# A change to a kernel

A Trainium2 kernel in Tile for eight cores. Each change is traced through the code before it is run; then its result is given, and at the end why.

## The inputs

From the reference program:

~~~python
kernel_name = 'mk_adaln_d1_jaxref_r8_2e1930'
~~~

The reference program's inputs, by name, type and shape, before any split over the cores:

~~~text
L0_attn_hidden_states: bfloat16 [16, 256, 128]
L0_attn_in_proj_w: bfloat16 [512, 128]
L0_attn_conv_w: bfloat16 [256, 32, 4]
L0_attn_conv_b: bfloat16 [256]
L0_attn_ln_g: bfloat16 [256]
L0_attn_ln_b: bfloat16 [256]
L0_attn_fc_w: bfloat16 [128, 256]
L0_attn_fc_b: bfloat16 [128]
L0_attn_cproj_w: bfloat16 [256, 128]
L0_attn_cproj_b: bfloat16 [256]
L0_attn_out_w: bfloat16 [128, 256]
L0_ffn_slot_query: bfloat16 [1, 16, 128]
L0_ffn_d_Wq: bfloat16 [128, 128]
L0_ffn_d_Wk: bfloat16 [128, 128]
L0_ffn_d_Wv: bfloat16 [128, 128]
L0_ffn_d_Wo: bfloat16 [128, 128]
L0_ffn_d_bq: bfloat16 [128]
L0_ffn_d_bk: bfloat16 [128]
L0_ffn_d_bv: bfloat16 [128]
L0_ffn_d_bo: bfloat16 [128]
L0_ffn_c_Wq: bfloat16 [128, 128]
L0_ffn_c_Wk: bfloat16 [128, 128]
L0_ffn_c_Wv: bfloat16 [128, 128]
L0_ffn_c_Wo: bfloat16 [128, 128]
L0_ffn_c_bq: bfloat16 [128]
L0_ffn_c_bk: bfloat16 [128]
L0_ffn_c_bv: bfloat16 [128]
L0_ffn_c_bo: bfloat16 [128]
L0_ffn_e_ln_g: bfloat16 [16, 128]
L0_ffn_e_ln_b: bfloat16 [16, 128]
L0_ffn_e_W1: bfloat16 [16, 128, 512]
L0_ffn_e_b1: bfloat16 [16, 512]
L0_ffn_e_Wg: bfloat16 [16, 128, 512]
L0_ffn_e_bg: bfloat16 [16, 512]
L0_ffn_e_W2: bfloat16 [16, 512, 128]
L0_ffn_e_b2: bfloat16 [16, 128]
L0_c: bfloat16 [16, 128]
L0_wmod: bfloat16 [128, 768]
~~~

## The kernel

This version passes the check below.

~~~python
import numpy as np
from concourse import mybir
from concourse.libnrt import PhysicalAddress, get_dma_mask_from_physical, logical_to_physical_core_id
AX = ("core_a", "core_b", "hbm")
BF = mybir.dt.bfloat16
H = mybir.dt.float16
F32 = mybir.dt.float32
ALU = mybir.AluOpType
ACT = mybir.ActivationFunctionType
X = mybir.AxisListType.X
GROUPS = [list(range(8))]
EPS = 1e-5
QS = float(1.0 / np.sqrt(8.0))
def input_shard_spec():
    return {
        "L0_attn_hidden_states": (AX, None, None),
        "L0_c": (AX, None),
        "L0_ffn_e_W1": (AX, None, None),
        "L0_ffn_e_Wg": (AX, None, None),
        "L0_ffn_e_W2": (AX, None, None),
        "L0_ffn_e_b1": (AX, None),
        "L0_ffn_e_bg": (AX, None),
        "L0_ffn_e_b2": (AX, None),
        "L0_ffn_e_ln_b": (AX, None),
    }
def _constants():
    p = np.arange(128)
    cd = np.eye(128) - 1.0 / 256
    hd = p // 8
    mask8 = (p[:, None] // 16 == (np.arange(64) // 8)[None, :])
    dmask = np.stack([(h * 8 + p[:, None] // 16 == hd[None, :]) for h in range(2)], 1).reshape(128, 256)
    maskh = (hd[:, None] == np.arange(16)[None, :])
    sel = (p[:, None] % 16 == np.arange(16)[None, :])
    r17 = np.zeros((128, 32))
    for q in range(16):
        r17[q, 2 * q:2 * q + 2] = 1
    r17[16, :] = 1
    return np.concatenate([cd, dmask, mask8, maskh, sel, r17], 1).astype(np.float16)
def kernel(tc, ins, outs):
    nc = tc.nc
    with tc.sbuf_pool(name="sb", bufs=1) as sb, tc.psum_pool(name="px", bufs=1) as px, tc.psum_pool(name="ps", bufs=6) as psp:
        with tc.manual_schedule():
            ob = _body(tc, ins, sb, px, psp)
        _gather(tc, outs[0], ob, sb)
def _gather(tc, out, ob, sb):
    nc = tc.nc
    E = mybir.EngineType
    ov = out[:].rearrange("(r b) (p i) d -> b p r (i d)", b=2, i=2)
    oa = [sb.tile([128, 8, 256], BF, name=f"oa{b}") for b in range(2)]
    split = [[(1, 4), (4, 8)], [(1, 4), (4, 6), (6, 8)]]
    with tc.collective(replica_groups=GROUPS, shared_outs=[o[:] for o in oa], sems=5) as cc:
        sem = {(b, r): cc.sems[b * len(split[0]) + k] for b in range(2) for k, (lo, hi) in enumerate(split[b]) for r in range(lo, hi)}
        for arm in tc.SwitchCoreId([E.Pool, E.SP], n=128):
            r = arm.logical % 8
            phys = [logical_to_physical_core_id(arm.logical - r + k, arm.node_id_4) for k in range(8)]
            pa = PhysicalAddress.from_phys(phys[0])
            for b in range(2):
                if r:
                    cc.remote_dma(oa[b][:, r, :], ob[b][:], remote_sem=sem[b, r], pid=pa.pnc, routing_id=pa.rid,
                                  dma_engine_mask=get_dma_mask_from_physical(int(arm) % 128, phys[0]))
                    continue
                if b == 0:
                    cc.wait_entry_barrier(synchronizes=[])
                nc.sync.dma_start(out=ov[b][:, 0, :], in_=ob[b][:])
                for lo, hi in split[b]:
                    n = sum(bin(get_dma_mask_from_physical(phys[k] % 128, phys[0])).count("1") for k in range(lo, hi))
                    cc.wait_inc(sem[b, lo], n, acquire=[oa[b][:, lo:hi, :]])
                    nc.sync.dma_start(out=ov[b][:, lo:hi, :], in_=oa[b][:, lo:hi, :])
def _body(tc, ins, sb, px, psp):
    nc = tc.nc
    I = lambda k: ins["L0_" + k]
    t_rest = nc.inline_tensor(_constants(), name="crest")
    V, S, P, T = nc.vector, nc.scalar, nc.gpsimd, nc.tensor
    def bc(ap, axis, n):
        a = ap.unsqueeze(axis)
        shp = list(a.shape)
        shp[axis] = n
        return a.to_broadcast(shp)
    def t(shape, dt=H, name=None):
        return sb.tile(shape, dt, name=name)
    def ps(shape, dt=F32, name=None):
        return psp.tile(shape, dt, name=name, tag="ps")
    def group(mms, last_stop=True):
        for n, (o, l, r) in enumerate(mms):
            T.matmul(o, l, r, start=n == 0, stop=last_stop and n == len(mms) - 1, skip_group_check=True)
    def fill(n, into=None):
        w = ps([128, 2, 128], name="warm") if into is None else into
        for k in range(n):
            T.matmul(w[:], ones[:], bc(ones[:], 1, 2), start=True, stop=True)
    xs = t([128, 2, 2, 128], BF, name="xs")
    cr = t([128, 512], H, name="cr")
    cw = t([128, 2, 32, 4], BF, name="cw")
    wil = t([32, 8, 128], BF, name="wil")
    wig = t([128, 2, 128], BF, name="wig")
    cs = t([2, 128], BF, name="cs")
    wm = t([128, 768], BF, name="wm")
    fcw = t([128, 256], BF, name="fcw")
    oww = t([128, 256], BF, name="oww")
    cpw = t([128, 2, 128], BF, name="cpw")
    va = t([10, 128], BF, name="va")
    vb = t([22, 128], BF, name="vb")
    sq17 = t([17, 128], BF, name="sq17")
    dwq, dwk, dwv, dwo = (t([128, 128], BF, name="d" + n) for n in ("wq", "wk", "wv", "wo"))
    cwq, cwk, cwv, cwo = (t([128, 128], BF, name="c" + n) for n in ("wq", "wk", "wv", "wo"))
    w1 = t([128, 2, 512], BF, name="w1")
    wg = t([128, 2, 512], BF, name="wg")
    w2 = t([128, 2, 4, 128], BF, name="w2")
    bcol = t([128, 2, 2, 4], BF, name="bcol")
    b2r = t([1, 256], BF, name="b2r")
    ident_t = t([128, 128], name="ident")
    identb = t([128, 128], BF, name="identb")
    ones = t([128, 128], name="ones")
    co = t([128, 128], name="co")
    o128 = t([128, 128], name="o128")
    i256 = t([128, 1], name="i256")
    mh = t([128, 4], F32, name="mh")
    epst = t([128, 1], F32, name="epst")
    ht = t([128, 2, 260], name="ht")
    vd = [t([128, 2, 2, 65], name=f"vd{b}") for b in range(2)]
    mm = [t([128, 2, 128], name=f"mm{b}") for b in range(2)]
    vx = [t([128, 2, 128], name=f"vx{b}") for b in range(2)]
    row = lambda ap: ap.unsqueeze(0)
    sy, sa = nc.sync, nc.scalar
    sy.dma_start(out=xs[:], in_=I("attn_hidden_states")[:].rearrange("b (p i) d -> p b i d", i=2))
    sa.dma_start(out=cs[:], in_=I("c")[:])
    S.preload_act_table(ACT.Silu)
    sy.dma_start(out=cw[:], in_=I("attn_conv_w")[:].rearrange("(c p) i k -> p c i k", p=128))
    sy.dma_start(out=wm[:], in_=I("wmod")[:])
    sy.dma_start(out=wig[:], in_=I("attn_in_proj_w")[256:512, :].rearrange("(c p) d -> p c d", p=128))
    sy.dma_start(out=wil[:], in_=I("attn_in_proj_w")[0:256, :].rearrange("(a p) d -> p a d", p=32))
    sy.dma_start(out=fcw[:], in_=I("attn_fc_w")[:])
    sy.dma_start(out=cr[:], in_=t_rest[:])
    sy.dma_start(out=oww[:], in_=I("attn_out_w")[:])
    sy.dma_start(out=va[6:7, :], in_=row(I("attn_fc_b")[:]))
    sy.dma_start(out=cpw[:], in_=I("attn_cproj_w")[:].rearrange("(c p) h -> p c h", p=128))
    sy.dma_start(out=sq17[0:16, :], in_=I("ffn_slot_query")[0])
    sy.dma_start(out=dwq[:], in_=I("ffn_d_Wq")[:])
    sy.dma_start(out=dwk[:], in_=I("ffn_d_Wk")[:])
    sy.dma_start(out=dwo[:], in_=I("ffn_d_Wo")[:])
    sy.dma_start(out=vb[0:1, :], in_=row(I("ffn_d_bv")[:]))
    sy.dma_start(out=vb[1:2, :], in_=row(I("ffn_c_bq")[:]))
    sy.dma_start(out=vb[2:3, :], in_=row(I("ffn_c_bv")[:]))
    sy.dma_start(out=vb[3:4, :], in_=row(I("ffn_c_bo")[:]))
    sy.dma_start(out=vb[4:20, :], in_=I("ffn_e_ln_g")[:])
    sy.dma_start(out=vb[20:22, :], in_=I("ffn_e_ln_b")[:])
    sy.dma_start(out=sq17[16:17, :], in_=row(I("ffn_d_bo")[:]))
    sy.dma_start(out=dwv[:], in_=I("ffn_d_Wv")[:])
    sy.dma_start(out=w1[:], in_=I("ffn_e_W1")[:].rearrange("e d f -> d e f"))
    sy.dma_start(out=wg[:], in_=I("ffn_e_Wg")[:].rearrange("e d f -> d e f"))
    sy.dma_start(out=bcol[:, 0], in_=I("ffn_e_b1")[:].rearrange("e (q c) -> q e c", c=4))
    sy.dma_start(out=bcol[:, 1], in_=I("ffn_e_bg")[:].rearrange("e (q c) -> q e c", c=4))
    sy.dma_start(out=cwq[:], in_=I("ffn_c_Wq")[:])
    sy.dma_start(out=cwo[:], in_=I("ffn_c_Wo")[:])
    sy.dma_start(out=b2r[:], in_=row(I("ffn_e_b2")[:].rearrange("e f -> (e f)")))
    sy.dma_start(out=w2[:], in_=I("ffn_e_W2")[:].rearrange("e (p c) d -> p e c d", c=4))
    sy.dma_start(out=cwk[:], in_=I("ffn_c_Wk")[:])
    sy.dma_start(out=cwv[:], in_=I("ffn_c_Wv")[:])
    P.memset(ident_t[:], 0.0)
    P.affine_select(out=ident_t[:], in_=ident_t[:], pattern=[[-1, 128]], compare_op=ALU.not_equal, fill=1.0, base=0, channel_multiplier=1)
    P.dma_start(out=va[0:2, :], in_=I("attn_conv_b")[:].rearrange("(c p) -> c p", p=128))
    P.dma_start(out=va[2:4, :], in_=I("attn_ln_g")[:].rearrange("(c p) -> c p", p=128))
    P.dma_start(out=va[4:6, :], in_=I("attn_ln_b")[:].rearrange("(c p) -> c p", p=128))
    P.dma_start(out=va[9:10, :], in_=row(I("ffn_d_bq")[:]))
    P.dma_start(out=va[7:9, :], in_=I("attn_cproj_b")[:].rearrange("(c p) -> c p", p=128))
    ident = ident_t[:]
    idb = identb[:]
    cd = cr[:, 0:128]
    dmask = cr[:, 128:384].rearrange("p (h d) -> p h d", h=2)
    mask8 = cr[:, 384:448]
    maskh = cr[:, 448:464]
    sel = cr[:, 464:480]
    r17 = cr[0:17, 480:512]
    V.memset(ones[:], 1.0)
    V.memset(mh[:], -0.5)
    V.memset(ht[:, :, 0:3], 0.0)
    V.memset(i256[:], 1.0 / 256)
    V.memset(epst[:], EPS)
    V.tensor_copy(identb[:], ident)
    V.memset(co[:], -1.0 / 256)
    V.memset(o128[:], 1.0 / 128)
    for b in range(2):
        V.memset(vd[b][:, :, :, 64:65], 1.0)
        V.memset(mm[b][:], 0.0)
        V.memset(vx[b][:], 0.0)
    fill(10)
    xf = xs[:].rearrange("p b i d -> p (b i) d")
    st1 = t([128, 4, 6], F32, name="st1")
    mv1 = t([128, 4, 2], F32, name="mv1")
    ve1 = t([128, 4], F32, name="ve1")
    rs1 = t([128, 4], F32, name="rs1")
    xn = t([128, 4, 128], name="xn")
    sc = t([128, 2], F32, name="sc")
    s3 = t([128, 3, 2], BF, name="s3")
    sr1 = t([128, 2], F32, name="sr1")
    sr2 = t([128, 2], F32, name="sr2")
    pc = ps([128, 2], BF, name="pc")
    T.transpose(pc[:], cs[:], idb[0:2, 0:2])
    fill(2)
    S.activation(sc[:], pc[:], ACT.Silu)
    V.bn_stats(out=st1[:, 0, :], in_=xf[:, 0, :])
    V.bn_stats(out=st1[:, 1, :], in_=xf[:, 1, :])
    V.bn_aggr(out=mv1[:, 0, :], in_=st1[:, 0, :])
    V.bn_aggr(out=mv1[:, 1, :], in_=st1[:, 1, :])
    V.bn_stats(out=st1[:, 2, :], in_=xf[:, 2, :])
    V.tensor_scalar(ve1[:, 0:2], mv1[:, 0:2, 1], EPS, None, ALU.add)
    P.tensor_tensor(rs1[:, 0:2], ve1[:, 0:2], mh[:, 0:2], ALU.pow)
    V.bn_stats(out=st1[:, 3, :], in_=xf[:, 3, :])
    V.tensor_copy(s3[:, 0, :], sc[:])
    V.bn_aggr(out=mv1[:, 2, :], in_=st1[:, 2, :])
    V.tensor_tensor(sr1[:], sc[:], s3[:, 0, :], ALU.subtract)
    V.bn_aggr(out=mv1[:, 3, :], in_=st1[:, 3, :])
    V.tensor_copy(s3[:, 1, :], sr1[:])
    V.tensor_scalar(ve1[:, 2:4], mv1[:, 2:4, 1], EPS, None, ALU.add)
    V.tensor_tensor(sr2[:], sr1[:], s3[:, 1, :], ALU.subtract)
    P.tensor_tensor(rs1[:, 2:4], ve1[:, 2:4], mh[:, 0:2], ALU.pow)
    V.tensor_copy(s3[:, 2, :], sr2[:])
    cwT = t([32, 2, 4, 128], BF, name="cwT")
    wf = t([128, 2, 4, 128], name="wf")
    wgt = t([128, 2, 128], name="wgt")
    for c in range(2):
        pcw = ps([32, 4, 128], BF, name="pcw")
        for k in range(4):
            T.transpose(pcw[:, k, :], cw[:, c, :, k], idb)
        S.copy(cwT[:, c], pcw[:])
    pgw = ps([128, 2, 128], BF, name="pgw")
    pm = ps([128, 6, 3, 2], name="pm")
    for n, j in enumerate((1, 4)):
        T.matmul(pm[:, j, 0, :], ones[0:1, :], ones[0:1, 0:2], start=n == 0, stop=False, skip_group_check=True)
    for c in range(2):
        T.transpose(pgw[:, c, :], wig[:, c, :], idb)
    S.copy(wgt[:], pgw[:])
    for j in range(6):
        T.matmul(pm[:, j].rearrange("p k b -> p (k b)"), wm[:, j * 128:(j + 1) * 128], s3[:].rearrange("p k b -> p (k b)"), start=False, stop=j == 5, skip_group_check=True)
    def fuse(c):
        pwf = ps([128, 4, 128], name="pwf")
        for g in range(4):
            T.matmul(pwf[:, :, 32 * g:32 * g + 32], wil[:, 4 * c + g, :], cwT[:, c, :, 32 * g:32 * g + 32], start=True, stop=True)
        S.copy(wf[:, c], pwf[:])
    mod = t([128, 6, 2], F32, name="mod")
    def xnorm(j):
        V.tensor_scalar(xn[:, j, :], xf[:, j, :], mv1[:, j, 0:1], rs1[:, j:j + 1], ALU.subtract, ALU.mult)
    def hT(b):
        pt = ps([128, 2, 128], H, name="pt")
        for i in range(2):
            T.transpose(pt[:, i, :], xn[:, 2 * b + i, :], ident)
        V.tensor_scalar(ht[:, b, 3:259].rearrange("p (q i) -> p i q", i=2), pt[:], mod[:, 1, b:b + 1], mod[:, 0, b:b + 1], ALU.mult, ALU.add)
    vaf = t([128, 10], F32, name="vaf")
    vab = t([128, 10], name="vab")
    ga_a = t([128, 2, 2], F32, name="ga_a")
    ga_s = t([128, 2, 2], F32, name="ga_s")
    gg = t([128, 2, 2], F32, name="gg")
    hs = [t([128, 2, 256], name=f"hs{b}") for b in range(2)]
    hq = [t([128, 2, 256], BF, name=f"hq{b}") for b in range(2)]
    sg = [t([128, 2, 256], name=f"sg{b}") for b in range(2)]
    pcv = {}
    def gates(b):
        pg = px.tile([128, 2, 256], F32, name=f"pg{b}", tag=f"X{b}")
        for c in range(2):
            T.matmul(pg[:, c, :], wgt[:, c, :], ht[:, b, 3:259], start=True, stop=True)
        return pg
    def silu(b, pg):
        for c in range(2):
            S.activation(sg[b][:, c, :], pg[:, c, :], ACT.Silu)
    def conv(b, c, taps=range(4)):
        p = pcv[b, c] = pcv.get((b, c)) or ps([128, 256], name="pcv")
        for k in taps:
            T.matmul(p[:], wf[:, c, k, :], ht[:, b, k:k + 256], start=k == 0, stop=k == 3)
    def gate(b, c):
        V.scalar_tensor_tensor(hs[b][:, c, :], pcv[b, c][:], vaf[:, c:c + 1], sg[b][:, c, :], ALU.add, ALU.mult)
    owt = t([128, 2, 2, 128], name="owt")
    fcg = t([128, 2, 128], name="fcg")
    fcp = t([128, 2, 128], name="fcp")
    fct = t([128, 2, 128], name="fct")
    dg = t([128, 2, 2, 128], name="dg")
    pst = [[None, None], [None, None]]
    msq = [t([128, 2], F32, name=f"msq{b}") for b in range(2)]
    ve = [t([128, 2], F32, name=f"ve{b}") for b in range(2)]
    rs = [t([128, 2], name=f"rs{b}") for b in range(2)]
    fcs = [t([128, 256], F32, name=f"fcs{b}") for b in range(2)]
    pf = [None, None]
    def moment(b, k):
        src = (hq, hs)[k]
        p = ps([128, 2], name="pst")
        for i in range(2):
            for c in range(2):
                T.matmul(p[:, i:i + 1], src[b][:, c, i::2], i256[:], start=c == 0, stop=c == 1)
        pst[b][k] = p
    def square(b, c):
        V.tensor_tensor(hq[b][:, c, :], hs[b][:, c, :], hs[b][:, c, :], ALU.mult)
    xnorm(0)
    xnorm(1)
    P.tensor_scalar(xn[:, 3, :], xf[:, 3, :], mv1[:, 3, 0:1], rs1[:, 3:4], ALU.subtract, ALU.mult)
    V.tensor_reduce(mod[:], pm[:].rearrange("p j k b -> p j b k"), X, ALU.add)
    xnorm(2)
    hT(0)
    fuse(0)
    fuse(1)
    pva = ps([128, 10], BF, name="pva")
    T.transpose(pva[:], va[:], idb[0:10, 0:10])
    pfc = ps([128, 2, 128], BF, name="pfc")
    for c in range(2):
        T.transpose(pfc[:, c, :], fcw[:, c * 128:(c + 1) * 128], idb)
    V.tensor_copy(vaf[:], pva[:])
    V.tensor_copy(fcp[:], pfc[:])
    for c in range(2):
        P.tensor_tensor(fcg[:, c, :], fcp[:, c, :], vaf[:, 2 + c:3 + c].to_broadcast([128, 128]), ALU.mult)
    V.tensor_scalar(ga_s[:], mod[:, 2::3, :], 0.0, -0.5, ALU.is_ge, ALU.add)
    V.tensor_copy(vab[:], pva[:])
    pg0 = gates(0)
    silu(0, pg0)
    hT(1)
    V.scalar_tensor_tensor(ga_a[:], ga_s[:], 4.0, mod[:, 2::3, :], ALU.mult, ALU.mult)
    conv(0, 0)
    conv(0, 1)
    pg1 = gates(1)
    conv(1, 0)
    gate(0, 0)
    V.scalar_tensor_tensor(gg[:], ga_a[:], 0.5, ga_s[:], ALU.max, ALU.mult)
    P.tensor_tensor(dg[:, 0], bc(ident, 1, 2), bc(gg[:, 0, :], 2, 128), ALU.mult)
    P.tensor_tensor(dg[:, 1], bc(ident, 1, 2), bc(gg[:, 1, :], 2, 128), ALU.mult)
    S.activation(sg[1][:, 0, :], pg1[:, 0, :], ACT.Silu)
    S.square(hq[0][:, 0, :], hs[0][:, 0, :])
    S.activation(sg[1][:, 1, :], pg1[:, 1, :], ACT.Silu)
    gate(0, 1)
    square(0, 1)
    pfw = ps([128, 2, 128], name="pfw")
    for c in range(2):
        T.matmul(pfw[:, c, :], cd if c == 0 else co[:], fcg[:, 0, :], start=True, stop=False)
        T.matmul(pfw[:, c, :], co[:] if c == 0 else cd, fcg[:, 1, :], start=False, stop=True)
    moment(0, 1)
    conv(1, 1, (0, 1))
    S.square(msq[0][:], pst[0][1][:])
    S.copy(fct[:], pfw[:])
    moment(0, 0)
    conv(1, 1, (2, 3))
    gate(1, 0)
    S.square(hq[1][:, 0, :], hs[1][:, 0, :])
    pow_ = px.tile([128, 2, 256], F32, name="pow_", tag="X0")
    for c in range(2):
        T.matmul(pow_[:, c, :], oww[:, c * 128:(c + 1) * 128], dg[:, 0].rearrange("p b o -> p (b o)"), start=True, stop=True)
    S.copy(owt[:, 1].rearrange("p b o -> p (b o)"), pow_[:, 1, :])
    def var(b):
        V.scalar_tensor_tensor(ve[b][:], pst[b][0][:], EPS, msq[b][:], ALU.add, ALU.subtract)
        P.tensor_tensor(rs[b][:], ve[b][:], mh[:, 0:2], ALU.pow)
    def fcmm(b):
        pf[b] = ps([128, 256], name="pf")
        for c in range(2):
            T.matmul(pf[b][:], fct[:, c, :], hs[b][:, c, :], start=c == 0, stop=c == 1)
    wco = t([128, 2, 128], name="wco")
    var(0)
    gate(1, 1)
    square(1, 1)
    V.tensor_copy(owt[:, 0].rearrange("p b o -> p (b o)"), pow_[:, 0, :])
    sm = t([128, 2], F32, name="sm")
    dwoc = t([128, 128], name="dwoc")
    sqc = t([17, 128], name="sqc")
    ff = [t([128, 256], name=f"ff{b}") for b in range(2)]
    sf = [t([128, 256], name=f"sf{b}") for b in range(2)]
    prbs = [None, None]
    def rowscale_mm(b):
        prb = prbs[b] = ps([128, 2, 128], name="prb")
        for i in range(2):
            T.matmul(prb[:, i, :], rs[b][:, i:i + 1].to_broadcast([128, 128]), ident, start=True, stop=True)
    def rowscale(b):
        prb = prbs[b]
        V.tensor_tensor(ff[b][:].rearrange("p (q i) -> p i q", i=2), prb[:], fcs[b][:].rearrange("p (q i) -> p i q", i=2), ALU.mult)
    def silu_ff(b):
        S.activation(sf[b][:], ff[b][:], ACT.Silu, bias=fcb[:])
    Xp = [None, None]
    def xid(b):
        Xp[b] = px.tile([128, 2, 128], F32, name=f"X{b}", tag=f"X{b}")
        T.matmul(Xp[b][:].rearrange("p i d -> p (i d)"), ident, xs[:, b].rearrange("p i d -> p (i d)"), start=True, stop=False, skip_group_check=True)
    def xbase(b, c):
        T.matmul(Xp[b][:], vab[:, 7 + c:8 + c].to_broadcast([128, 128]), bc(owt[:, c, b, :], 1, 2), start=False, stop=False, skip_group_check=True)
        for i in range(2):
            T.matmul(Xp[b][:, i, :], hs[b][:, c, i::2], owt[:, c, b, :], start=False, stop=False, skip_group_check=True)
    def xadd(b):
        for i in range(2):
            T.matmul(Xp[b][:, i, :], sf[b][:, i::2], wco[:, b, :], start=False, stop=True, skip_group_check=True)
    vbf = t([128, 22], F32, name="vbf")
    vbb = t([128, 22], name="vbb")
    sqt = t([128, 16], name="sqt")
    wkt = t([128, 128], name="wkt")
    qh = t([128, 16], name="qh")
    qx = t([128, 16, 16], name="qx")
    qk = t([128, 256], name="qk")
    bqs = t([128, 1], F32, name="bqs")
    fcmm(0)
    S.copy(fcs[0][:], pf[0][:])
    psq = ps([128, 144], BF, name="psq")
    T.transpose(psq[:, 0:16], sq17[0:16, :], idb[0:16, 0:16])
    xid(1)
    moment(1, 1)
    pfb = ps([128, 1], name="pfb")
    for c in range(2):
        T.matmul(pfb[:], fcp[:, c, :], vab[:, 4 + c:5 + c], start=c == 0, stop=c == 1)
    T.transpose(psq[:, 16:144], dwk[:], idb)
    S.square(msq[1][:], pst[1][1][:])
    S.copy(sqt[:], psq[:, 0:16])
    fcb = t([128, 1], F32, name="fcb")
    V.tensor_tensor(fcb[:], pfb[:], vaf[:, 6:7], ALU.add)
    moment(1, 0)
    rowscale_mm(0)
    var(1)
    rowscale(0)
    fcmm(1)
    S.copy(fcs[1][:], pf[1][:])
    pco = ps([128, 256], name="pco")
    for c in range(2):
        T.matmul(pco[:], cpw[:, c, :], owt[:, c].rearrange("p b o -> p (b o)"), start=c == 0, stop=c == 1)
    pqh = ps([128, 16], name="pqh")
    T.matmul(pqh[:], dwq[:], sqt[:], start=True, stop=True)
    V.tensor_copy(wco[:].rearrange("p b o -> p (b o)"), pco[:])
    silu_ff(0)
    S.copy(wkt[:], psq[:, 16:144])
    V.tensor_scalar(qh[:], pqh[:], vaf[:, 9:10], QS, ALU.add, ALU.mult)
    P.tensor_tensor(qx[:], bc(qh[:], 1, 16), bc(maskh, 2, 16), ALU.mult)
    xid(0)
    xbase(0, 0)
    xbase(0, 1)
    V.tensor_reduce(sm[:, 0:1], dwo[:], X, ALU.add)
    V.tensor_copy(sm[:, 1:2], fcs[1][:, 0:1])
    rowscale_mm(1)
    rowscale(1)
    xadd(0)
    silu_ff(1)
    pvb = ps([128, 22], BF, name="pvb")
    T.transpose(pvb[:], vb[:], idb[0:22, 0:22])
    S.copy(vbb[:], pvb[:])
    S.copy(vbf[:], pvb[:])
    xbase(1, 0)
    xbase(1, 1)
    pqk = ps([128, 256], name="pqk")
    T.matmul(pqk[:], wkt[:], qx[:].rearrange("p h q -> p (h q)"), start=True, stop=True)
    xadd(1)
    h2 = t([128, 2, 256], name="h2")
    st2 = [t([128, 2, 6], F32, name=f"st2{b}") for b in range(2)]
    mv2 = [t([128, 2, 2], F32, name=f"mv2{b}") for b in range(2)]
    ve2 = [t([128, 2], F32, name=f"ve2{b}") for b in range(2)]
    rs2 = [t([128, 2], F32, name=f"rs2{b}") for b in range(2)]
    nmn = t([128, 2, 2], F32, name="nmn")
    xc2 = t([128, 2, 2, 128], name="xc2")
    xn2 = [t([128, 2, 128], name=f"xn2{b}") for b in range(2)]
    def ln2_stats(b):
        for i in range(2):
            V.bn_stats(out=st2[b][:, i, :], in_=Xp[b][:, i, :])
        for i in range(2):
            V.bn_aggr(out=mv2[b][:, i, :], in_=st2[b][:, i, :])
    def ln2_T(b):
        pt = ps([128, 2, 128], H, name="pt2")
        for i in range(2):
            T.transpose(pt[:, i, :], xn2[b][:, i, :], ident)
        V.tensor_scalar(h2[:, b, :], pt[:].rearrange("p i q -> p (i q)"), mod[:, 4, b:b + 1], mod[:, 3, b:b + 1], ALU.mult, ALU.add)
    w1v = w1[:].rearrange("p e (q c) -> p e c q", c=4)
    wgv = wg[:].rearrange("p e (q c) -> p e c q", c=4)
    pwb = ps([128, 2, 2, 4], name="pwb")
    for k, wv in enumerate((w1v, wgv)):
        for e in range(2):
            for c in range(4):
                T.matmul(pwb[:, e, k, c:c + 1], wv[:, e, c, :], vbb[:, 20 + e:21 + e], start=True, stop=True)
    bsum = t([128, 2, 2, 4], name="bsum")
    def ln2_scale(b):
        V.tensor_scalar(ve2[b][:], mv2[b][:, :, 1], EPS, None, ALU.add)
        V.tensor_scalar(nmn[:, b, :], mv2[b][:, :, 0], -1.0, None, ALU.mult)
        P.tensor_tensor(rs2[b][:], ve2[b][:], mh[:, 0:2], ALU.pow)
        for i in range(2):
            S.activation(xc2[:, b, i, :], Xp[b][:, i, :], ACT.Identity, bias=nmn[:, b, i:i + 1])
    ln2_stats(0)
    ln2_scale(0)
    S.copy(qk[:], pqk[:])
    fill(6)
    def ln2_norm(b, i):
        V.tensor_scalar(xn2[b][:, i, :], xc2[:, b, i, :], rs2[b][:, i:i + 1], None, ALU.mult)
    ln2_stats(1)
    ln2_norm(0, 0)
    ln2_scale(1)
    S.preload_act_table_set("natural_log_exp_and_others")
    ln2_norm(0, 1)
    V.tensor_tensor(bsum[:], pwb[:], bcol[:].rearrange("p k e c -> p e k c"), ALU.add)
    ln2_T(0)
    ln2_norm(1, 0)
    ln2_norm(1, 1)
    nm = [t([128, 2], BF, name=f"nm{b}") for b in range(2)]
    et = [t([128, 2, 256], name=f"et{b}") for b in range(2)]
    rd = [t([128, 2], F32, name=f"rd{b}") for b in range(2)]
    sr = [t([128, 2, 16], name=f"sr{b}") for b in range(2)]
    qt = t([128, 2, 256], name="qt")
    pS = {}
    pST = {}
    half = lambda i: slice(128 * i, 128 * i + 128)
    def scores(b, h):
        pS[b, h] = ps([128, 256], name="pS")
        T.matmul(pS[b, h][:], qk[:, half(h)], h2[:, b, :], start=True, stop=True)
    def smax(b, h):
        V.tensor_reduce(nm[b][:, h:h + 1], pS[b, h][:], X, ALU.max, negate=True)
    def scoresT(b, h):
        pST[b, h] = ps([128, 2, 128], name="pST")
        group([(pST[b, h][:, i, :], h2[:, b, half(i)], qk[:, half(h)]) for i in range(2)], last_stop=False)
    def values(b, copy):
        pv = ps([128, 2, 128], name="pv")
        for i in range(2):
            T.matmul(pv[:, i, :], h2[:, b, i * 128:(i + 1) * 128], dwv[:], start=True, stop=True)
        copy(vd[b][:, :, :, 0:64], pv[:].rearrange("p i (h d) -> p i h d", h=2))
    def probs(b, h):
        T.matmul(pST[b, h][:], nm[b][:, h:h + 1].to_broadcast([128, 128]), bc(ident, 1, 2), start=False, stop=True, skip_group_check=True)
        S.activation(et[b][:, :, half(h)], pST[b, h][:], ACT.Exp)
    def pool_out(b):
        pn = ps([128, 2, 66], name="pn")
        for h in range(2):
            for i in range(2):
                T.matmul(pn[:, h, 0:65], et[b][:, i, h * 128:(h + 1) * 128], vd[b][:, i, h, :], start=i == 0, stop=i == 1)
        V.reciprocal(rd[b][:], pn[:, :, 64])
        V.tensor_tensor(mm[b][:].rearrange("p h (a d) -> p (h a) d", a=2)[:, ::3, :], pn[:, :, 0:64], bc(mask8, 1, 2), ALU.mult)
        V.tensor_tensor(sr[b][:], bc(sel, 1, 2), bc(rd[b][:], 2, 16), ALU.mult)
    def pool_fin(b):
        for h in range(2):
            T.matmul(pot[:, b, :], mm[b][:, h, :], sr[b][:, h, :], start=h == 0, stop=h == 1)
    def queries(b):
        pq = ps([128, 256], name="pq")
        T.matmul(pq[:], cwq[:], h2[:, b, :], start=True, stop=True)
        S.activation(qt[:, b, :], pq[:], ACT.Identity, bias=bqs[:], scale=QS)
    scores(0, 0)
    scores(0, 1)
    smax(0, 0)
    ln2_T(1)
    values(0, S.copy)
    scoresT(0, 0)
    scoresT(0, 1)
    probs(0, 0)
    smax(0, 1)
    scores(1, 0)
    scores(1, 1)
    V.tensor_scalar(sm[:, 0:1], sm[:, 0:1], 1.0 / 128, None, ALU.mult)
    V.tensor_scalar(bqs[:], vbf[:, 1:2], QS, None, ALU.mult)
    smax(1, 0)
    smax(1, 1)
    V.tensor_scalar(dwoc[:], dwo[:], sm[:, 0:1], None, ALU.subtract)
    probs(0, 1)
    scoresT(1, 0)
    scoresT(1, 1)
    V.tensor_reduce(sm[0:17, 1:2], sq17[:], X, ALU.add)
    values(1, V.tensor_copy)
    V.tensor_scalar(sm[0:17, 1:2], sm[0:17, 1:2], 1.0 / 128, None, ALU.mult)
    probs(1, 0)
    probs(1, 1)
    pool_out(0)
    queries(0)
    queries(1)
    fill(1)
    pool_out(1)
    V.tensor_scalar(sqc[:], sq17[:], sm[0:17, 1:2], None, ALU.subtract)
    pot = ps([128, 2, 16], name="pot")
    pool_fin(0)
    pool_fin(1)
    fill(2)
    ot = t([128, 16, 2], name="ot")
    V.tensor_scalar(ot[:].rearrange("p q b -> p b q"), pot[:], vbf[:, 0:1], None, ALU.add)
    otf = ot[:].rearrange("p q b -> p (q b)")
    poc = ps([128, 32], name="poc")
    T.matmul(poc[:], sqc[:], r17, start=True, stop=False)
    T.matmul(poc[:], dwoc[:], otf, start=False, stop=True)
    oq = t([128, 32], name="oq")
    S.square(oq[:], poc[:])
    po = ps([128, 32], name="po")
    T.matmul(po[:], sq17[:], r17, start=True, stop=False)
    T.matmul(po[:], dwo[:], otf, start=False, stop=True)
    pocg = t([128, 16, 2], F32, name="pocg")
    V.tensor_tensor(pocg[:], poc[:].rearrange("p (q b) -> p q b", b=2), bc(vbf[:, 4:20], 2, 2), ALU.mult)
    fill(1)
    pov = ps([128, 32], name="pov")
    T.matmul(pov[:], o128[:], oq[:], start=True, stop=True)
    lnv = t([128, 32], F32, name="lnv")
    ors = t([128, 32], F32, name="ors")
    S.activation(lnv[:], pov[:], ACT.Ln, bias=epst[:])
    S.activation(ors[:], lnv[:], ACT.Exp, scale=-0.5)
    ohs = t([128, 8, 4], name="ohs")
    V.tensor_tensor(ohs[:].rearrange("p s f -> p (s f)"), pocg[:].rearrange("p q b -> p (q b)"), ors[:], ALU.mult)
    S.preload_act_table(ACT.Silu)
    xin = t([128, 8, 4], name="xin")
    with tc.collective(replica_groups=GROUPS, shared_outs=[xin[:]], sems=1) as cc:
        (recv,) = cc.sems
        n = cc.remote_dma_broadcast_einops(xin[:], ohs[:], remote_sem=recv, rearrange="R p S f -> S p R f")
        cc.wait_inc(recv, n, acquire=[xin[:]])
    osb = t([128, 32], name="osb")
    V.tensor_copy(osb[:], po[:])
    pug = [ps([128, 2, 4, 16], name=f"pug{e}") for e in range(2)]
    for e in range(2):
        T.matmul(pug[e][:].rearrange("p k c n -> p (k c) n"), ident, bc(bsum[:, e].rearrange("p k c -> p (k c)"), 2, 16), start=True, stop=False, skip_group_check=True)
    py = ps([128, 2, 16], name="py")
    group([(py[:, e, :], b2r[0:1, e * 128:(e + 1) * 128], ones[0:1, 0:16]) for e in range(2)], last_stop=False)
    pct = ps([128, 128], BF, name="pct")
    T.transpose(pct[:], cwo[:], idb)
    cwt = t([128, 128], name="cwt")
    V.tensor_copy(cwt[:], pct[:])
    fill(5)
    pwo = ps([128, 256], name="pwo")
    T.matmul(pwo[:], cwt[:], dg[:, 1].rearrange("p b o -> p (b o)"), start=True, stop=True)
    fill(2)
    wog = t([128, 2, 128], name="wog")
    V.tensor_copy(wog[:].rearrange("p b o -> p (b o)"), pwo[:])
    orp = t([128, 2, 8, 16], name="orp")
    yrp = t([128, 2, 8, 16], name="yrp")
    V.tensor_copy(orp[:], bc(osb[:].rearrange("p (q b) -> p b q", b=2), 2, 8))
    su = [t([128, 2, 64], name=f"su{e}") for e in range(2)]
    ug = [t([128, 4, 16], name=f"ug{e}") for e in range(2)]
    for e in range(2):
        for k, wv in ((0, w1v), (1, wgv)):
            for c in range(4):
                T.matmul(pug[e][:, k, c, :].rearrange("p (r b) -> p r b", b=2), wv[:, e, c, :], xin[:, :, 2 * e:2 * e + 2], start=False, stop=(k, c) == (1, 3), skip_group_check=True)
        S.activation(su[e][:].rearrange("p k f -> p (k f)"), pug[e][:].rearrange("p k c n -> p (k c n)"), ACT.Silu)
        V.tensor_tensor(ug[e][:].rearrange("p c n -> p (c n)"), su[e][:, 0, :], su[e][:, 1, :], ALU.mult)
    fill(2)
    for e in range(2):
        for c in range(4):
            T.matmul(py[:, e, :], w2[:, e, c, :], ug[e][:, c, :], start=False, stop=(e, c) == (1, 3), skip_group_check=True)
    ys = t([128, 8, 4], name="ys")
    V.tensor_copy(ys[:].rearrange("p s (e b) -> p e s b", b=2), py[:].rearrange("p e (s b) -> p e s b", b=2))
    S.preload_act_table_set("natural_log_exp_and_others")
    yb = t([128, 8, 4], name="yb")
    with tc.collective(replica_groups=GROUPS, shared_outs=[yb[:]], sems=1) as cc:
        (recv,) = cc.sems
        n = cc.remote_dma_broadcast_einops(yb[:], ys[:], remote_sem=recv, rearrange="R p S f -> S p R f")
        cc.wait_inc(recv, n, acquire=[yb[:]])
    for b in range(2):
        T.matmul(Xp[b][:], vbb[:, 2:3].to_broadcast([128, 128]), bc(wog[:, b, :], 1, 2), start=False, stop=False, skip_group_check=True)
        T.matmul(Xp[b][:], vbb[:, 3:4].to_broadcast([128, 128]), bc(dg[:, 1, b, :], 1, 2), start=False, stop=False, skip_group_check=True)
    fill(2)
    pk = ps([128, 16, 2], name="pk")
    T.matmul(pk[:].rearrange("p k b -> p (k b)"), cwk[:], osb[:], start=True, stop=False)
    T.matmul(pk[:].rearrange("p k b -> p (k b)"), cwk[:], yb[:].rearrange("p s f -> p (s f)"), start=False, stop=True)
    kx = [t([128, 16, 16], name=f"kx{b}") for b in range(2)]
    kxf = [k[:].rearrange("p h k -> p (h k)") for k in kx]
    nx = [t([128, 2, 16], BF, name=f"nx{b}") for b in range(2)]
    nxx = [t([128, 2, 16, 16], BF, name=f"nxx{b}") for b in range(2)]
    ec = [t([128, 2, 256], BF, name=f"ec{b}") for b in range(2)]
    pC = [None, None]
    pCT = {}
    def keys(b):
        V.tensor_tensor(kx[b][:], bc(pk[:, :, b], 1, 16), bc(maskh, 2, 16), ALU.mult)
        for i in range(2):
            T.matmul(pC[b][i], qt[:, b, half(i)], kxf[b], start=True, stop=True)
    def rescore(b, i):
        p = ps([128, 2, 128], name="pCT")
        group([(p[:, h, :], kxf[b][:, half(h)], qt[:, b, half(i)]) for h in range(2)], last_stop=False)
        pCT[b, i] = p
    def max_(b, i):
        V.tensor_reduce(nx[b][:, i, :], pC[b][i].rearrange("p (h k) -> p h k", k=16), X, ALU.max, negate=True)
    def spread(eng, b, i):
        eng(nxx[b][:, i], bc(nx[b][:, i, :], 2, 16))
    def submax(b, i):
        for h in range(2):
            T.matmul(pCT[b, i][:, h, :], nxx[b][:, i, h * 8:(h + 1) * 8].rearrange("p h k -> p (h k)"), ident, start=False, stop=h == 1, skip_group_check=True)
    def exp_(b, i):
        S.activation(ec[b][:, :, half(i)], pCT[b, i][:], ACT.Exp)
    def vmask(b):
        o = vx[b][:].rearrange("p h (a d) -> p (h a) d", a=2)[:, ::3, :]
        V.tensor_tensor(o, pvx[:, b, :].rearrange("p (h d) -> p h d", h=2), bc(mask8, 1, 2), ALU.mult)
    on = [t([128, 256], name=f"on{b}") for b in range(2)]
    lnd = [t([128, 256], F32, name=f"lnd{b}") for b in range(2)]
    rdc = [t([128, 256], F32, name=f"rdc{b}") for b in range(2)]
    ob = [t([128, 256], BF, name=f"ob{b}") for b in range(2)]
    pD = {}
    pN = {}
    def sums(b, i, k, n=0):
        p = (pD, pN)[k][b, i] = ps([128, 128], name="pDN"[:2 + k])
        for h in range(2):
            T.matmul(p[:], (dmask, vx[b])[k][:, h, :], ec[b][:, h, half(i)], start=h == 0, stop=h == 1)
    def ln_(b, i):
        S.activation(lnd[b][:, half(i)], pD[b, i][:], ACT.Ln)
    def inv(b, i):
        S.activation(rdc[b][:, half(i)], lnd[b][:, half(i)], ACT.Exp, scale=-1.0)
    def project(b, i):
        V.tensor_tensor(on[b][:, half(i)], pN[b, i][:], rdc[b][:, half(i)], ALU.mult)
    def residual(b, i):
        T.matmul(Xp[b][:, i, :], on[b][:, half(i)], wog[:, b, :], start=False, stop=True, skip_group_check=True)
    S.copy(yrp[:], bc(yb[:].rearrange("p s (e b) -> p b (s e)", b=2), 2, 8))
    pC[0] = [ps([128, 256], name="pC") for i in range(2)]
    fill(1, pC[0][0][:].rearrange("p (a c) -> p a c", a=2))
    pC[0] = [p[:] for p in pC[0]]
    keys(0)
    rescore(0, 0)
    rescore(0, 1)
    pvx = ps([128, 2, 128], name="pvx")
    p = ps([128, 2, 256], name="pC1")
    pC[1] = [p[:, i, :] for i in range(2)]
    keys(1)
    group([(pvx[:, b, :], r[:, b].rearrange("p h k -> p (h k)"), cwv[:]) for b in range(2) for r in (orp, yrp)])
    rescore(1, 0)
    max_(0, 0)
    spread(S.copy, 0, 0)
    max_(0, 1)
    spread(V.tensor_copy, 0, 1)
    max_(1, 0)
    max_(1, 1)
    vmask(0)
    spread(V.tensor_copy, 1, 0)
    spread(V.tensor_copy, 1, 1)
    vmask(1)
    submax(0, 0)
    exp_(0, 0)
    rescore(1, 1)
    submax(0, 1)
    exp_(0, 1)
    sums(0, 0, 0)
    ln_(0, 0)
    sums(0, 1, 0)
    ln_(0, 1)
    inv(0, 0)
    inv(0, 1)
    sums(0, 0, 1)
    sums(0, 1, 1)
    project(0, 0)
    project(0, 1)
    submax(1, 0)
    exp_(1, 0)
    submax(1, 1)
    exp_(1, 1)
    residual(0, 0)
    residual(0, 1)
    V.tensor_copy(ob[0][:], Xp[0][:].rearrange("p i d -> p (i d)"))
    sums(1, 0, 0)
    ln_(1, 0)
    sums(1, 1, 0)
    ln_(1, 1)
    inv(1, 0)
    inv(1, 1)
    sums(1, 0, 1)
    sums(1, 1, 1)
    project(1, 0)
    project(1, 1)
    residual(1, 0)
    residual(1, 1)
    S.copy(ob[1][:], Xp[1][:].rearrange("p i d -> p (i d)"))
    return ob
~~~

## The check

Each version is built for the chip and then run in the instruction-level simulator with its race detector on. The run must end, and the outputs must be finite and agree with the reference within bounds. A version can fail by a data race, a semaphore race, a deadlock, NaN or inf, wrong values, a read of memory that it has not written, or a refusal by the build. The simulator fills memory that was never written with NaN and refuses most reads of bytes that still belong to an earlier tile. Tile gives a tile its slot at its first write; tiles of one tag take their slots in the order in which the code first writes them, while other ready work may be reordered; a deadlock over slots is found when the kernel is built.

## Change 1, to the kernel above

~~~diff
--- before.py
+++ after.py
@@ -31,11 +31,12 @@
     dmask = np.stack([(h * 8 + p[:, None] // 16 == hd[None, :]) for h in range(2)], 1).reshape(128, 256)
     maskh = (hd[:, None] == np.arange(16)[None, :])
     sel = (p[:, None] % 16 == np.arange(16)[None, :])
+    maskk = (hd[:, None] % 8 == np.arange(8)[None, :])
     r17 = np.zeros((128, 32))
     for q in range(16):
         r17[q, 2 * q:2 * q + 2] = 1
     r17[16, :] = 1
-    return np.concatenate([cd, dmask, mask8, maskh, sel, r17], 1).astype(np.float16)
+    return np.concatenate([cd, dmask, mask8, maskh, sel, r17, maskk], 1).astype(np.float16)
 def kernel(tc, ins, outs):
     nc = tc.nc
     with tc.sbuf_pool(name="sb", bufs=1) as sb, tc.psum_pool(name="px", bufs=1) as px, tc.psum_pool(name="ps", bufs=6) as psp:
@@ -88,7 +89,7 @@
         for k in range(n):
             T.matmul(w[:], ones[:], bc(ones[:], 1, 2), start=True, stop=True)
     xs = t([128, 2, 2, 128], BF, name="xs")
-    cr = t([128, 512], H, name="cr")
+    cr = t([128, 520], H, name="cr")
     cw = t([128, 2, 32, 4], BF, name="cw")
     wil = t([32, 8, 128], BF, name="wil")
     wig = t([128, 2, 128], BF, name="wig")
@@ -170,6 +171,7 @@
     maskh = cr[:, 448:464]
     sel = cr[:, 464:480]
     r17 = cr[0:17, 480:512]
+    maskk = cr[:, 512:520]
     V.memset(ones[:], 1.0)
     V.memset(mh[:], -0.5)
     V.memset(ht[:, :, 0:3], 0.0)
@@ -628,20 +630,22 @@
     pk = ps([128, 16, 2], name="pk")
     T.matmul(pk[:].rearrange("p k b -> p (k b)"), cwk[:], osb[:], start=True, stop=False)
     T.matmul(pk[:].rearrange("p k b -> p (k b)"), cwk[:], yb[:].rearrange("p s f -> p (s f)"), start=False, stop=True)
-    kx = [t([128, 16, 16], name=f"kx{b}") for b in range(2)]
+    kx = [t([128, 8, 16], name=f"kx{b}") for b in range(2)]
     kxf = [k[:].rearrange("p h k -> p (h k)") for k in kx]
     nx = [t([128, 2, 16], BF, name=f"nx{b}") for b in range(2)]
     nxx = [t([128, 2, 16, 16], BF, name=f"nxx{b}") for b in range(2)]
     ec = [t([128, 2, 256], BF, name=f"ec{b}") for b in range(2)]
+    hp = lambda h: slice(64 * h, 64 * h + 64)
     pC = [None, None]
     pCT = {}
     def keys(b):
-        V.tensor_tensor(kx[b][:], bc(pk[:, :, b], 1, 16), bc(maskh, 2, 16), ALU.mult)
-        for i in range(2):
-            T.matmul(pC[b][i], qt[:, b, half(i)], kxf[b], start=True, stop=True)
+        V.tensor_tensor(kx[b][:], bc(pk[:, :, b], 1, 8), bc(maskk, 2, 16), ALU.mult)
+        for i in range(2):
+            for h in range(2):
+                T.matmul(pC[b][i][:, half(h)], qt[hp(h), b, half(i)], kxf[b][hp(h), :], start=True, stop=True, skip_group_check=True)
     def rescore(b, i):
         p = ps([128, 2, 128], name="pCT")
-        group([(p[:, h, :], kxf[b][:, half(h)], qt[:, b, half(i)]) for h in range(2)], last_stop=False)
+        group([(p[:, h, :], kxf[b][hp(h), :], qt[hp(h), b, half(i)]) for h in range(2)], last_stop=False)
         pCT[b, i] = p
     def max_(b, i):
         V.tensor_reduce(nx[b][:, i, :], pC[b][i].rearrange("p (h k) -> p h k", k=16), X, ALU.max, negate=True)
@@ -662,15 +666,16 @@
     pD = {}
     pN = {}
     def sums(b, i, k, n=0):
-        p = (pD, pN)[k][b, i] = ps([128, 128], name="pDN"[:2 + k])
+        p = pC[0][i][:, 0:128] if (b, k) == (0, 0) else ps([128, 128], name="pDN"[:2 + k])[:]
+        (pD, pN)[k][b, i] = p
         for h in range(2):
-            T.matmul(p[:], (dmask, vx[b])[k][:, h, :], ec[b][:, h, half(i)], start=h == 0, stop=h == 1)
+            T.matmul(p, (dmask, vx[b])[k][:, h, :], ec[b][:, h, half(i)], start=h == 0, stop=h == 1, skip_group_check=True)
     def ln_(b, i):
-        S.activation(lnd[b][:, half(i)], pD[b, i][:], ACT.Ln)
+        S.activation(lnd[b][:, half(i)], pD[b, i], ACT.Ln)
     def inv(b, i):
         S.activation(rdc[b][:, half(i)], lnd[b][:, half(i)], ACT.Exp, scale=-1.0)
     def project(b, i):
-        V.tensor_tensor(on[b][:, half(i)], pN[b, i][:], rdc[b][:, half(i)], ALU.mult)
+        V.tensor_tensor(on[b][:, half(i)], pN[b, i], rdc[b][:, half(i)], ALU.mult)
     def residual(b, i):
         T.matmul(Xp[b][:, i, :], on[b][:, half(i)], wog[:, b, :], start=False, stop=True, skip_group_check=True)
     S.copy(yrp[:], bc(yb[:].rearrange("p s (e b) -> p b (s e)", b=2), 2, 8))
@@ -708,13 +713,13 @@
     inv(0, 0)
     inv(0, 1)
     sums(0, 0, 1)
-    sums(0, 1, 1)
-    project(0, 0)
-    project(0, 1)
     submax(1, 0)
     exp_(1, 0)
     submax(1, 1)
     exp_(1, 1)
+    sums(0, 1, 1)
+    project(0, 0)
+    project(0, 1)
     residual(0, 0)
     residual(0, 1)
     V.tensor_copy(ob[0][:], Xp[0][:].rearrange("p i d -> p (i d)"))
~~~

### Trace

1. The diff, hunk by hunk.
 - `_constants()` gains `maskk` of 8 columns, appended after `r17`.
 - `cr` grows from `[128, 512]` to `[128, 520]`, and `maskk = cr[:, 512:520]`.
 - `kx[b]` shrinks to `[128, 8, 16]`; `hp(h)` is partitions 0:64 or 64:128.
 - `keys` and `rescore` replace full-height matmuls with ones whose operands are on `hp(h)`. They write `pC[b][i]` and the `pCT` tiles, tag `ps`.
 - `sums(0, i, 0)` writes `pC[0][i][:, 0:128]` in place of a fresh `ps` tile. `pD` and `pN` now hold access patterns, so `ln_` and `project` drop `[:]`.
 - `sums(0, 1, 1)`, `project(0, 0)` and `project(0, 1)` move below `exp_(1, 1)`.

2. Do the constant columns line up? 128 + 256 + 64 + 16 + 16 + 32 = 512, and 8 more make 520. The DMA `sy.dma_start(out=cr[:], in_=t_rest[:])` fills all 520, so `cr[:, 512:520]` is `maskk`, written before any use. SBUF grows by 16 bytes per partition in `cr`, while the two `kx` tiles shrink by 256 bytes each. This closes.

3. Is the head arithmetic right? Partition p belongs to head `p // 8`, and `maskk[p, j]` is 1 where `(p // 8) % 8 == j`. Partition 5 gives j = 0 (head 0). Partition 69 gives head 8 and again j = 0. Thus `kx[p, j, k] = pk[p, k, b]` for the head of p modulo 8.
 With contraction over 64:128 only, column (j, k) holds head 8 + j. It goes to `pC[b][i][:, half(1)]`, columns 128:256, which in the old layout are heads 8 to 15. For h = 0, columns 0:128 are heads 0 to 7. The dropped partitions contributed exact zeros, so the values agree with the old product.

4. Shapes and engines of the `kx` write: `bc(pk[:, :, b], 1, 8)` and `bc(maskk, 2, 16)` are both `[128, 8, 16]`. One input is in PSUM and one in SBUF, the output is in SBUF, and VectorE may take that. `kxf[b]` is `[128, 128]`, so `kxf[b][hp(h), :]` is `[64, 128]`, matching `qt[hp(h), b, half(i)]` at `[64, 128]`. Both operands start at partition 0 or at 64. The Trainium skill's page on TensorE says that the row tile follows the operands' start partition and that 64 is allowed. Nothing is refused on this ground.

5. Accumulate flags. In `keys`, both halves use `start=True` in one bank. The second start clears the bank's written bits but not the data, and no later matmul accumulates onto that product, so the first half survives. For b = 1 the four matmuls share one bank `pC1`, with the same result. In `rescore`, n = 0 clears the bank, n = 1 finds clear bits in its own columns and overwrites, and `submax` with `start=False` adds to both. If the matmuls land in issue order, the values hold.

6. Which row tiles write which bank? For `keys(0)`, i = 0, the two successive TensorE instructions are:
 - h = 0: operands on partitions 0:64, row tile 0, output `pC[0][0][:, 0:128]`;
 - h = 1: operands on partitions 64:128, row tile 64, output `pC[0][0][:, 128:256]`.
 The output tile is `[128, 256]` fp32, 1024 bytes, inside one 2 KiB bank. Both write all 128 partitions, hence all four quadrants of that bank. The pattern repeats for i = 1 in its own bank, for `keys(1)` four times in one bank, and in every `rescore`, where `p` is `[128, 2, 128]` and row tiles 0 and 64 write its two halves.

7. Does anything order the two writes in step 6? The question is whether queue order on TensorE is enough. The skill's PSUM page states that different row tiles may not access one PSUM bank at the same time and that software must synchronise them. Two TensorE writes from different row tiles of one tiling mode into one bank and quadrant were measured to raise the collision error, at 4 or more fp32 columns per matmul. Here there are 128 columns.
 The TensorE page explains why they overlap: matmuls on distinct row groups run concurrently, starting about 4 ns apart. Starting and finishing in program order does not stop them writing in the same cycles.
 The printed code puts no wait, other engine's work or dependency between h = 0 and h = 1. They read disjoint operand partitions and write disjoint columns. Tile serialises a same-bank pair of two engines, but gives two TensorE instructions queue order alone, which does not cover row tiles. `skip_group_check=True` adds no wait. The pair is unordered: a bank conflict.

8. Did the old code have such a pair? The narrow matmuls seen, `ones[0:1, :]`, `wil[:, ...]` on 32 partitions, `sqc` on 17 and `b2r[0:1]`, all start at partition 0, so all lie in row tile 0. The start at partition 64 is new, so the run of the earlier version says nothing about it.

9. Slots of tag `ps`, with six slots. First writes run `pk`, `pC[0][0]` (by `fill`), `pC[0][1]`, `pCT(0,0)`, `pCT(0,1)`, `pC1`: six tiles. `pvx` takes the slot of `pk`, freed once `kx[1]` is written. Then `rescore(1, 0)` needs a seventh.
 Before, `max_(0, 0)` freed `pC[0][0]`; now that tile lives to `ln_(0, 0)`, whose `sums(0, 0, 0)` is behind `rescore(1, 0)` on TensorE. Is that a cycle? `pC1` ends at `max_(1, 1)` and `pvx` at `vmask(1)`. VectorE reaches both with only `pC`, `nx` and `pvx` data already produced, and the copy `spread(S.copy, 0, 0)` needs only `nx[0]`. So a slot comes free without TensorE moving.
 `rescore(1, 1)` can take the slot of `pvx` or of `pCT(0,0)` after `exp_(0, 0)`. No cycle shows.

10. Reuse of `pC[0][i]` by `sums`: its readers are `max_(0, 0)` and `max_(0, 1)`. The write needs `ec[0]`, which follows `submax`, which needs `nxx` derived from those maxima. Its first matmul has `start=True` and covers all of columns 0:128, which `ln_` reads. The order closes. Its operands are full height, so it brings no extra row tile.

11. Moved lines: `sums(0, 1, 1)` reads `vx[0]` and `ec[0]`, both written earlier, and `project` reads `rdc[0]` from `inv`. `residual(0, i)` still follows `project`. The `pN` tiles and the `pD` tiles for b = 1 find slots as the `pCT` tiles and other earlier tiles end. Nothing fails here.

12. Weighing. Layout, head arithmetic, slots and the reuse of `pC` hold. One fault remains: adjacent matmuls from row tiles 0 and 64 into one bank with nothing between them, met first in `keys(0)` and again in each `rescore`. It is expected to be reported as a PSUM bank conflict before any value is compared. The doubt is whether the detector resolves row tiles within TensorE; if it does not, the values would agree.

Verdict before the run: it fails with a data race (chance of passing: 30 in 100).

### Result

The version failed with a data race.

~~~text
concourse.bass_interp.WorkerRaceCondition: Worker process crashed during simulation: 1 (exit code 1), 2 (exit code 1), 3 (exit code 1), 4 (exit code 1), 5 (exit code 1), 6 (exit code 1), 7 (exit code 1)
Worker 1 raised bass_rust.PsumBankConflict: PSUM bank conflict (core 0): PE WRITE(pC_780) and the earlier PE WRITE(pC_780) both use PSUM bank 2, partitions 0-31, and nothing orders them: the earlier instruction is PE instruction #482 and engine PE is only synchronized with PE instructions through #478. PSUM collision: two Tensor Engine matmuls from different row tiles (stationary operands at SBUF partitions 0 and 64, tiling mode 64x128) write the same PSUM bank quadrant (partitions 0-127 and 0-127) without ordering. The PE array runs different row tiles of one tiling mode concurrently; on trn2 [cut]
Prior Instruction I-784 :  PE Matmult wait:S[DVE_88]>=104 out=[dt.float32@pC_780_set:[[256, 128], [1, 128]]] in=[dt.float16@kx0_763_set:[[128, 64], [1, 128]], dt.float16@qt_569_set:[[512, 64], [1, 128]]] start_tensor_calc=True stop_tensor_calc=True tile_size=(64, 128) tile_position=(0, 0) ldweights=False  layer=timed_kernel
Current Instruction I-785 :  PE Matmult out=[dt.float32@pC_780_set+128:[[256, 128], [1, 128]]] in=[dt.float16@kx0_763_set+8192:[[128, 64], [1, 128]], dt.float16@qt_569_set+32768:[[512, 64], [1, 128]]] start_tensor_calc=True stop_tensor_calc=True tile_size=(64, 128) tile_position=(64, 0) ldweights=False  update:S[PE_88]+=3 layer=timed_kernel
Prior Instruction Traceback:
File "kernel.py", line 44, in kernel
ob = _body(tc, ins, sb, px, psp)
File "kernel.py", line 685, in _body
keys(0)
File "kernel.py", line 645, in keys
T.matmul(pC[b][i][:, half(h)], qt[hp(h), b, half(i)], kxf[b][hp(h), :], start=True, stop=True, skip_group_check=True)
~~~

## Trying a fix

Steps 6 and 7 found this. I-784 and I-785 are the h = 0 and h = 1 matmuls of keys(0) into pC_780, PSUM bank 2; PE is synchronized only through #478, before #482. The message is cut. Each row tile needs its own bank, in rescore too.

~~~diff
--- before.py
+++ after.py
@@ -643,18 +643,20 @@
         for i in range(2):
             for h in range(2):
-                T.matmul(pC[b][i][:, half(h)], qt[hp(h), b, half(i)], kxf[b][hp(h), :], start=True, stop=True, skip_group_check=True)
-    def rescore(b, i):
+                T.matmul(pC[h][:, b, i, :], qt[hp(h), b, half(i)], kxf[b][hp(h), :], start=True, stop=True, skip_group_check=True)
+    def rescore(b, h):
         p = ps([128, 2, 128], name="pCT")
-        group([(p[:, h, :], kxf[b][hp(h), :], qt[hp(h), b, half(i)]) for h in range(2)], last_stop=False)
-        pCT[b, i] = p
+        group([(p[:, i, :], kxf[b][hp(h), :], qt[hp(h), b, half(i)]) for i in range(2)], last_stop=False)
+        pCT[b, h] = p
     def max_(b, i):
-        V.tensor_reduce(nx[b][:, i, :], pC[b][i].rearrange("p (h k) -> p h k", k=16), X, ALU.max, negate=True)
+        for h in range(2):
+            V.tensor_reduce(nx[b][:, i, h * 8:(h + 1) * 8], pC[h][:, b, i, :].rearrange("p (h k) -> p h k", k=16), X, ALU.max, negate=True)
     def spread(eng, b, i):
         eng(nxx[b][:, i], bc(nx[b][:, i, :], 2, 16))
     def submax(b, i):
         for h in range(2):
-            T.matmul(pCT[b, i][:, h, :], nxx[b][:, i, h * 8:(h + 1) * 8].rearrange("p h k -> p (h k)"), ident, start=False, stop=h == 1, skip_group_check=True)
+            T.matmul(pCT[b, h][:, i, :], nxx[b][:, i, h * 8:(h + 1) * 8].rearrange("p h k -> p (h k)"), ident, start=False, stop=True, skip_group_check=True)
     def exp_(b, i):
-        S.activation(ec[b][:, :, half(i)], pCT[b, i][:], ACT.Exp)
+        for h in range(2):
+            S.activation(ec[b][:, h, half(i)], pCT[b, h][:, i, :], ACT.Exp)
     def vmask(b):
         o = vx[b][:].rearrange("p h (a d) -> p (h a) d", a=2)[:, ::3, :]
@@ -667,5 +669,5 @@
     pN = {}
     def sums(b, i, k, n=0):
-        p = pC[0][i][:, 0:128] if (b, k) == (0, 0) else ps([128, 128], name="pDN"[:2 + k])[:]
+        p = pC[i][:, 0, 0, :] if (b, k) == (0, 0) else ps([128, 128], name="pDN"[:2 + k])[:]
         (pD, pN)[k][b, i] = p
         for h in range(2):
@@ -680,13 +682,10 @@
         T.matmul(Xp[b][:, i, :], on[b][:, half(i)], wog[:, b, :], start=False, stop=True, skip_group_check=True)
     S.copy(yrp[:], bc(yb[:].rearrange("p s (e b) -> p b (s e)", b=2), 2, 8))
-    pC[0] = [ps([128, 256], name="pC") for i in range(2)]
-    fill(1, pC[0][0][:].rearrange("p (a c) -> p a c", a=2))
-    pC[0] = [p[:] for p in pC[0]]
+    pC = [ps([128, 2, 2, 128], name="pC") for h in range(2)]
+    fill(1, pC[0][:, 0])
     keys(0)
     rescore(0, 0)
     rescore(0, 1)
     pvx = ps([128, 2, 128], name="pvx")
-    p = ps([128, 2, 256], name="pC1")
-    pC[1] = [p[:, i, :] for i in range(2)]
     keys(1)
     group([(pvx[:, b, :], r[:, b].rearrange("p h k -> p (h k)"), cwv[:]) for b in range(2) for r in (orp, yrp)])
~~~

Each pC and pCT tile now has one row tile, so no bank receives both. Each pC tile is exactly 2 KiB and holds both batches. At most six ps slots are live: rescore(1, 0) follows the release of pk, rescore(1, 1) that of pvx by vmask(1). The main risk is whether full-height submax writes after row tile 64 count as ordered; the max_ reads after keys(1) should order them. A pass is likely. Chance of passing: 85 in 100.

The patched version passed the check.

The run passes with `keys` and `rescore` banked by row tile; it was not run on a chip. This cures the fault. "no bank receives both" is too wide: `submax` and `sums` add full-height matmuls to the banks of row tile 64. The `max_` reads order `submax` for b = 0; for b = 1 the waits on `ec[0]` do. Given up: `max_(0, i)` now shares its banks with `keys(1)` and waits for it.

## Why change 1 failed

The deciding rule is in the message and in the Trainium skill's PSUM page: matmuls from different row tiles of one tiling mode run concurrently and must not write one bank × quadrant unordered. Before the change both operands spanned all 128 partitions, so these matmuls used one full-height row tile. A chip would be harmed: that page measured error 1004 for such pairs at 4 or more columns.

The trace in hindsight. The forecast was right, by the right cause. Step 7 decided it, resting on the bank and quadrant count of step 6. `keys(1)` issues four matmuls into `pC1`, which is the pair of step 6 twice, not "four times" as that step says; the verdict does not turn on it. Step 11 says that the remaining tiles "find slots" without a count. The result settles the doubt of step 12: the detector does tell row tiles apart within TensorE. The pass of the patched version supports the head arithmetic of step 3, since `maskk` and the write of `kx` are kept. It does not test the slot order of step 9, because `pC1` is gone and the `pCT` tiles are divided by h. The reuse of step 10 passed in the new layout, where `sums` also follows the `max_(1, i)` reads of the same banks. The trace named no second fault.

To carry over. When a change splits a contraction into partition halves, check whether matmuls starting at different partitions, here 0 and 64, write the same PSUM bank and quadrant with no wait between them. TensorE queue order does not separate row tiles.
